# A change to a kernel

A Trainium2 kernel in Tile for eight cores. Each change is traced through the code before it is run; then its result is given, and at the end why.

## The inputs

From the reference program:

~~~python
kernel_name = 'mk_prb_d1_jaxref_r8_b80a78'
~~~

The reference program's inputs, by name, type and shape, before any split over the cores:

~~~text
L0_attn_x: bfloat16 [2, 2048, 128]
L0_attn_W_spin: bfloat16 [128, 128]
L0_attn_b_spin: bfloat16 [128]
L0_attn_W_global: bfloat16 [128, 128]
L0_attn_W_J: bfloat16 [128, 128]
L0_attn_beta: bfloat16 [1]
L0_ffn_Wg: bfloat16 [16, 128]
L0_ffn_bg: bfloat16 [16]
L0_ffn_Wgu: bfloat16 [16, 128, 256]
L0_ffn_bgu: bfloat16 [16, 256]
L0_ffn_Wd: bfloat16 [16, 128, 128]
L0_ffn_bd: bfloat16 [16, 128]
~~~

## The kernel

This version passes the check below. Lines that stand in the diff are not repeated here, as marked.

~~~python
import numpy as np
import ml_dtypes
from concourse import mybir, bass
from concourse.libnrt import logical_to_physical_core_id, PhysicalAddress, get_dma_mask_from_physical
A = mybir.ActivationFunctionType
ALU = mybir.AluOpType
AX = mybir.AxisListType
ET = mybir.EngineType
BF = mybir.dt.bfloat16
F16 = mybir.dt.float16
F32 = mybir.dt.float32
I32 = mybir.dt.int32
U32 = mybir.dt.uint32
U16 = mybir.dt.uint16
def input_shard_spec():
    return {"L0_attn_x": ("core_a", ("core_b", "hbm"), None)}
def consts():
    p = np.arange(128)
    cb = np.zeros((128, 528), np.float32)
    cb[:, 0:128] = np.eye(128)
    cb[:, 128:256] = (p[:, None] < p[None, :])
    cb[:, 256:384] = np.eye(128) - 1.0 / 128
    cb[0:16, 384:400] = np.eye(16)
    cb[16, 384:400] = 1.0
    cb[:, 400:528] = np.tile(64.0 * np.arange(16), 8)[None, :]
    ch = np.zeros((128, 352), np.float32)
    ch[:, 0:128] = (p[:, None] % 16 == p[None, :] % 16)
    ch[:, 128:136] = (p[:, None] // 16 == np.arange(8)[None, :])
    ch[:, 136:152] = np.arange(16)[None, :]
    ch[:, 152:216] = 16.0 * np.arange(64)[None, :]
    ch[:, 216:224] = p[:, None] + 128.0 * np.array([0, 0, 1, 1, 0, 0, 1, 1])[None, :]
    ch[0:16, 224:352] = (np.arange(16)[:, None] == p[None, :] % 16)
    return cb.astype(ml_dtypes.bfloat16), ch.astype(np.float16)
def phys(logical, node4):
    return logical_to_physical_core_id(logical, node4, trn_type="TRN2")
def kernel(tc, ins, outs):
    nc = tc.nc
    x = ins["L0_attn_x"][0]
    out = outs[0]
    cbn, chn = consts()
    cb_d = nc.inline_tensor(cbn, name="cb_d")
    ch_d = nc.inline_tensor(chn, name="ch_d")
    with tc.sbuf_pool(name="sb", bufs=1) as sb, tc.psum_pool(name="ps", bufs=1) as ps:
        def T(shape, dt, name):
            return sb.tile(shape, dt, name=name)
        def PS(shape, dt, tag, bufs, name):
            return ps.tile(shape, dt, name=name, tag=tag, bufs=bufs)
        def M(shape, dt, name):
            return PS(shape, dt, "M", 3, name)
        every = T([128, 2, 8, 256], BF, "every")
        KR = T([128, 3, 512], BF, "KR")
        V = T([128, 4, 512], BF, "V")
        V4 = V[:].rearrange("p s (c h) -> p s c h", c=4)
        xo = T([128, 4, 128], BF, "xo")
        cb = T([128, 528], BF, "cb")
        ch = T([128, 352], F16, "ch")
        ws = T([128, 128], BF, "ws")
        wj = T([128, 128], BF, "wj")
        wgl = T([128, 128], BF, "wgl")
        wgt = T([16, 128], BF, "wgt")
        bcol = T([128, 1], BF, "bcol")
        beta = T([128, 1], BF, "beta")
        bg = T([128, 16], BF, "bg")
        bgu = T([17, 256], BF, "bgu")
# ... lines 65 to 86 stand in the diff
        eh = cb[0:17, 384:400]
        e64 = cb[0:1, 400:528]
        sel = ch[:, 0:128]
        maskc = ch[:, 128:136]
        iota16 = ch[:, 136:152]
# ... lines 92 to 97 stand in the diff
        nc.vector.memset(eps[:], 1e-5)
        nc.scalar.preload_act_table_set("natural_log_exp_and_others")
        dispi = T([128, 130], U16, "dispi")
# ... lines 101 to 393 stand in the diff
~~~

## The check

Each version is built for the chip and then run in the instruction-level simulator with its race detector on. The run must end, and the outputs must be finite and agree with the reference within bounds. A version can fail by a data race, a semaphore race, a deadlock, NaN or inf, wrong values, a read of memory that it has not written, or a refusal by the build. The simulator fills memory that was never written with NaN and refuses most reads of bytes that still belong to an earlier tile. Tile gives a tile its slot at its first write; tiles of one tag take their slots in the order in which the code first writes them, while other ready work may be reordered; a deadlock over slots is found when the kernel is built.

## Change 1, to the kernel above

~~~diff
--- before.py
+++ after.py
@@ -65,22 +65,19 @@
         bd = T([16, 128], BF, "bd")
         Wgu = T([128, 16, 256], BF, "Wgu")
         Wd = T([128, 16, 128], BF, "Wd")
+        Wgu_v = ins["L0_ffn_Wgu"].rearrange("e h f -> h e f")
+        Wd_v = ins["L0_ffn_Wd"].rearrange("e f h -> f e h")
         nc.sync.dma_start(out=xo[:], in_=x.rearrange("(p c) h -> p c h", p=128))
-        nc.sync.dma_start(out=cb[:], in_=cb_d[:, :])
         nc.sync.dma_start(out=wj[:], in_=ins["L0_attn_W_J"][:, :])
         nc.sync.dma_start(out=ws[:], in_=ins["L0_attn_W_spin"][:, :])
+        nc.sync.dma_start(out=cb[:], in_=cb_d[:, :])
         nc.sync.dma_start(out=wgt[:], in_=ins["L0_ffn_Wg"][:, :])
         nc.sync.dma_start(out=bcol[:], in_=ins["L0_attn_b_spin"][:].rearrange("(p o) -> p o", o=1))
         nc.sync.dma_start(out=bg[:], in_=ins["L0_ffn_bg"][:].rearrange("(o e) -> o e", o=1).broadcast_to([128, 16]))
         nc.sync.dma_start(out=ch[:], in_=ch_d[:, :])
-        nc.sync.dma_start(out=Wgu[:], in_=ins["L0_ffn_Wgu"].rearrange("e h f -> h e f"))
         nc.gpsimd.memset(bgu[:], 1.0)
         nc.gpsimd.memset(bgu[:, 0::2], 0.0)
         nc.sync.dma_start(out=bgu[0:16, :], in_=ins["L0_ffn_bgu"][:, :])
-        nc.sync.dma_start(out=Wd[:], in_=ins["L0_ffn_Wd"].rearrange("e f h -> f e h"))
-        nc.sync.dma_start(out=wgl[:], in_=ins["L0_attn_W_global"][:, :])
-        nc.sync.dma_start(out=bd[:], in_=ins["L0_ffn_bd"][:, :])
-        nc.sync.dma_start(out=beta[:], in_=ins["L0_attn_beta"][:].rearrange("(o e) -> o e", o=1).broadcast_to([128, 1]))
         ident = cb[:, 0:128]
         Ut = cb[:, 128:256]
         Cm = cb[:, 256:384]
@@ -92,6 +89,8 @@
         iota16a = ch[:, 152:216]
         tok = ch[:, 216:224]
         rep = ch[0:16, 224:352]
+        warm = T([128, 512], BF, "warm")
+        nc.vector.memset(warm[:], 0.0)
         ones = T([128, 128], BF, "ones")
         nc.vector.memset(ones[:], 1.0)
         eps = T([128, 1], F32, "eps")
@@ -101,293 +100,398 @@
         nc.gpsimd.memset(dispi[:, 128:130], 0)
         combi = T([128, 66], U16, "combi")
         nc.gpsimd.memset(combi[:, 64:66], 0)
-        with tc.collective(replica_groups=[list(range(8))], shared_outs=[every[:], KR[:], V[:]], sems=4) as cc:
-            sem_k, sem_v, sem_a, sem_b = cc.sems
-            bst = T([128, 4, 6], F32, "bst")
-            mv = T([128, 4, 2], F32, "mv")
+        tasks = []
+        def at(t, fn, *a):
+            tasks.append((t, len(tasks), fn, a))
+        D = {}
+        bst = T([128, 4, 6], F32, "bst")
+        mv = T([128, 4, 2], F32, "mv")
+        lo = T([128, 4], F32, "lo")
+        ro = T([128, 4], F32, "ro")
+        xnT = T([128, 512], BF, "xnT")
+        xoT = T([128, 512], BF, "xoT")
+        def warmup(n):
+            w = PS([128, 512], F32, "S", 2, "w")
+            for _ in range(n):
+                nc.tensor.matmul(w[:], warm[:, 0:128], warm[:], start=True, stop=True)
+        def ln_stats():
             for b in range(4):
                 nc.vector.bn_stats(bst[:, b, :], xo[:, b, :])
             for b in range(4):
                 nc.vector.bn_aggr(mv[:, b, :], bst[:, b, :])
-            lo = T([128, 4], F32, "lo")
-            ro = T([128, 4], F32, "ro")
             nc.scalar.activation(lo[:], mv[:, :, 1], A.Ln, bias=eps[:, 0:1])
             nc.scalar.activation(ro[:], lo[:], A.Exp, scale=-0.5)
+            nc.scalar.preload_act_table_set("exp_and_others")
+        def ln_apply():
             for b in range(4):
                 nc.vector.tensor_scalar(V4[:, 0, b, :], xo[:, b, :], mv[:, b, 0:1], ro[:, b:b + 1], ALU.subtract, ALU.mult)
             pt2 = M([128, 512], BF, "pt2")
             for b in range(4):
                 nc.tensor.transpose(pt2[:, b * 128:(b + 1) * 128], V4[:, 0, b, :], ident)
-            xnT = T([128, 512], BF, "xnT")
-            nc.vector.tensor_copy(xnT[:], pt2[:])
+            D["pt2"] = pt2
+        def ln_out():
+            nc.vector.tensor_copy(xnT[:], D["pt2"][:])
             nc.vector.memset(V4[:, 0, :, 0], 1.0)
+        def exchange():
             for arm in tc.SwitchCoreId([ET.Pool], n=256):
                 lgc = arm.logical
                 rk = lgc % 8
                 me = int(arm) % 128
-                for (dst, src, sm) in ((KR, xnT, sem_k), (V, V, sem_v)):
+                for (dst, src, sm) in ((KR, xnT, D["sem_k"]), (V, V, D["sem_v"])):
                     for d in range(1, 4):
                         peer = phys(lgc - rk + (rk // 4) * 4 + (rk + d) % 4, arm.node_id_4)
                         pa_ = PhysicalAddress.from_phys(peer, node_id=arm.node_id_4)
                         o = dst[:, 3 - d, :] if dst is KR else dst[:, 4 - d, :]
                         i = src[:] if dst is KR else src[:, 0, :]
-                        cc.remote_dma(o, i, remote_sem=sm, pid=pa_.pnc, routing_id=pa_.rid,
-                                      dma_engine_mask=get_dma_mask_from_physical(me, peer))
-            cc.wait_inc(sem_k, 48, acquire=[KR[:]])
-            cc.wait_inc(sem_v, 48, acquire=[V[:, 1:4, :]])
+                        D["cc"].remote_dma(o, i, remote_sem=sm, pid=pa_.pnc, routing_id=pa_.rid,
+                                           dma_engine_mask=get_dma_mask_from_physical(me, peer))
+            D["cc"].wait_inc(D["sem_k"], 48, acquire=[KR[:]])
+            D["cc"].wait_inc(D["sem_v"], 48, acquire=[V[:, 1:4, :]])
+            for (o, i) in ((Wgu[:, 0:8, :], Wgu_v[:, 0:8, :]), (Wd[:, 0:8, :], Wd_v[:, 0:8, :]),
+                           (Wgu[:, 8:16, :], Wgu_v[:, 8:16, :]), (Wd[:, 8:16, :], Wd_v[:, 8:16, :])):
+                w = nc.sync.dma_start(out=o, in_=i)
+                tc.add_manual_dep(w.ins, D["vready"].ins.name) if False else None
+            nc.sync.dma_start(out=wgl[:], in_=ins["L0_attn_W_global"][:, :])
+            nc.sync.dma_start(out=bd[:], in_=ins["L0_ffn_bd"][:, :])
+            nc.sync.dma_start(out=beta[:], in_=ins["L0_attn_beta"][:].rearrange("(o e) -> o e", o=1).broadcast_to([128, 1]))
+        at(-1.0, warmup, 6)
+        at(1.1, ln_stats)
+        at(2.9, ln_apply)
+        at(4.0, ln_out)
+        at(4.3, exchange)
+        T1 = T([128, 128], BF, "T1")
+        MT = T([128, 128], BF, "MT")
+        cq = T([128, 1], F32, "cq")
+        wgh = T([128, 16], BF, "wgh")
+        wgo = T([128, 16], BF, "wgo")
+        def prep_q1():
             pw = PS([128, 128], F32, "G", 1, "pw")
             nc.tensor.matmul(pw[:], wj[:], ws[:], start=True, stop=True)
             t10 = T([128, 1], F32, "t10")
-            nc.vector.tensor_copy(t10[:], pw[:, 0:1])
-            T1 = T([128, 128], BF, "T1")
-            nc.vector.tensor_scalar(T1[:], pw[:], t10[:, 0:1], None, ALU.subtract)
+            nc.scalar.mul(t10[:], pw[:, 0:1], -1.0)
+            nc.scalar.activation(T1[:], pw[:], A.Identity, bias=t10[:, 0:1])
+        def prep_q2():
             pw2 = PS([128, 129], F32, "U", 1, "pw2")
             nc.tensor.matmul(pw2[:, 0:128], ws[:], T1[:], start=True, stop=True)
             nc.tensor.matmul(pw2[:, 128:129], T1[:], bcol[:], start=True, stop=True)
-            MT = T([128, 128], BF, "MT")
             nc.scalar.copy(MT[:], pw2[:, 0:128])
-            cq = T([128, 1], F32, "cq")
             nc.scalar.copy(cq[:], pw2[:, 128:129])
+        def raw_T():
             pt = M([128, 512], BF, "pt")
             for b in range(4):
                 nc.tensor.transpose(pt[:, b * 128:(b + 1) * 128], xo[:, b, :], ident)
-            xoT = T([128, 512], BF, "xoT")
-            nc.scalar.copy(xoT[:], pt[:])
+            D["pt"] = pt
+        def raw_out():
+            nc.vector.tensor_copy(xoT[:], D["pt"][:])
+        def prep_g1():
             pgw = PS([128, 16], BF, "G", 1, "pgw")
             nc.tensor.transpose(pgw[:], wgt[:], ident[0:16, 0:16])
             wgT = T([128, 16], BF, "wgT")
             nc.scalar.copy(wgT[:], pgw[:])
             pgc = PS([128, 16], F32, "G", 1, "pgc")
             nc.tensor.matmul(pgc[:], Cm, wgT[:], start=True, stop=True)
-            wgh = T([128, 16], BF, "wgh")
             nc.scalar.copy(wgh[:], pgc[:])
-            wgo = T([128, 16], BF, "wgo")
-            nc.vector.tensor_tensor(wgo[:], pgc[:], wgh[:], op=ALU.subtract)
+            D["pgc"] = pgc
+        def prep_g2():
+            nc.vector.tensor_tensor(wgo[:], D["pgc"][:], wgh[:], op=ALU.subtract)
+        at(1.9, prep_q1)
+        at(2.5, raw_T)
+        at(2.7, prep_q2)
+        at(2.75, prep_g1)
+        at(2.85, raw_out)
+        at(3.3, prep_g2)
+        QT = T([128, 512], BF, "QT")
+        def queries():
+            pq = PS([128, 512], F32, "U", 1, "pq")
+            nc.tensor.matmul(pq[:], MT[:], xnT[:], start=True, stop=True)
+            nc.scalar.activation(QT[:, 0:256], pq[:, 0:256], A.Identity, bias=cq[:, 0:1])
+            nc.scalar.activation(QT[:, 256:512], pq[:, 256:512], A.Identity, bias=cq[:, 0:1])
+        at(4.2, queries)
+        O = PS([128, 512], F32, "O", 1, "O")
+        def keys(c):
+            if c < 4:
+                return xnT[:, c * 128:(c + 1) * 128]
+            return KR[:, c // 4 - 1, (c % 4) * 128:(c % 4 + 1) * 128]
+        def score(hf, u):
+            S = PS([128, 2, 256], F32, "S", 2, "S")
+            for i in range(2):
+                nc.tensor.matmul(S[:, i, :], keys(2 * u + i), QT[:, 256 * hf:256 * hf + 256], start=True, stop=True)
+            e = sb.tile([128, 2, 256], BF, name="e", tag="e", bufs=6)
+            nc.scalar.activation(e[:], S[:], A.Exp, scale=float(1.0 / np.sqrt(128.0)))
+            D["e", hf, u] = e
+        def accum(hf, u):
+            e = D["e", hf, u]
+            for i in range(2):
+                c = 2 * u + i
+                nc.tensor.matmul(O[:, 256 * hf:256 * hf + 256], V4[:, c // 4, c % 4, :], e[:, i, :],
+                                 start=(hf == 0 and c == 0), stop=(c == 15), skip_group_check=True)
+        lg = T([128, 4, 16], F32, "lg")
+        lg2 = T([128, 4, 16], F32, "lg2")
+        m8 = T([128, 4, 8], F32, "m8")
+        i8 = T([128, 4, 8], U32, "i8")
+        oh = T([128, 8, 16], BF, "oh")
+        ohf = oh[:].rearrange("p g e -> p (g e)")
+        oh4 = oh[:].rearrange("p (f g) e -> p f g e", f=2)
+        sl = T([128, 8], I32, "sl")
+        wk = T([128, 4, 2], BF, "wk")
+        wh = T([128, 4, 2], BF, "wh")
+        xg = [T([128, 516], BF, f"xg{q}") for q in range(4)]
+        def logits():
             pl = M([128, 4, 16], F32, "pl")
             for b in range(4):
                 nc.tensor.matmul(pl[:, b, :], xoT[:, b * 128:(b + 1) * 128], wgh[:], start=True, stop=False)
                 nc.tensor.matmul(pl[:, b, :], xoT[:, b * 128:(b + 1) * 128], wgo[:], start=False, stop=True)
-            pq = PS([128, 512], F32, "U", 1, "pq")
-            nc.tensor.matmul(pq[:], MT[:], xnT[:], start=True, stop=True)
-            QT = T([128, 512], BF, "QT")
-            nc.vector.tensor_scalar(QT[:, 0:256], pq[:, 0:256], cq[:, 0:1], None, ALU.add)
-            nc.scalar.activation(QT[:, 256:512], pq[:, 256:512], A.Identity, bias=cq[:, 0:1])
-            O = PS([128, 512], F32, "O", 1, "O")
-            def keys(c):
-                if c < 4:
-                    return xnT[:, c * 128:(c + 1) * 128]
-                return KR[:, c // 4 - 1, (c % 4) * 128:(c % 4 + 1) * 128]
-            def score(hf, u):
-                S = PS([128, 2, 256], F32, "S", 2, "S")
-                for i in range(2):
-                    nc.tensor.matmul(S[:, i, :], keys(2 * u + i), QT[:, 256 * hf:256 * hf + 256], start=True, stop=True)
-                e = sb.tile([128, 2, 256], BF, name="e", tag="e", bufs=6)
-                nc.scalar.activation(e[:], S[:], A.Exp, scale=float(1.0 / np.sqrt(128.0)))
-                return e
-            def accum(hf, u, e):
-                for i in range(2):
-                    c = 2 * u + i
-                    nc.tensor.matmul(O[:, 256 * hf:256 * hf + 256], V4[:, c // 4, c % 4, :], e[:, i, :],
-                                     start=(hf == 0 and c == 0), stop=(c == 15), skip_group_check=True)
-            own = [score(hf, u) for hf in range(2) for u in range(2)]
-            lg = T([128, 4, 16], F32, "lg")
-            nc.vector.tensor_tensor(lg[:], pl[:], ro[:].rearrange("p (b o) -> p b o", o=1).broadcast_to([128, 4, 16]), op=ALU.mult)
-            lg2 = T([128, 4, 16], F32, "lg2")
+            D["pl"] = pl
+        def top2():
+            nc.vector.tensor_tensor(lg[:], D["pl"][:], ro[:].rearrange("p (b o) -> p b o", o=1).broadcast_to([128, 4, 16]), op=ALU.mult)
             nc.vector.tensor_tensor(lg2[:], lg[:], bg[:].rearrange("p (o e) -> p o e", o=1).broadcast_to([128, 4, 16]), op=ALU.add)
-            m8 = T([128, 4, 8], F32, "m8")
-            i8 = T([128, 4, 8], U32, "i8")
             for b in range(4):
                 nc.vector.max(m8[:, b, :], lg2[:, b, :])
             for b in range(4):
                 nc.vector.max_index(i8[:, b, :], m8[:, b, :], lg2[:, b, :])
-            oh = T([128, 8, 16], BF, "oh")
             nc.vector.tensor_tensor(oh[:].rearrange("p (b k) e -> p b k e", k=2),
                                     iota16.rearrange("p (a c e) -> p a c e", a=1, c=1).broadcast_to([128, 4, 2, 16]),
                                     i8[:, :, 0:2].rearrange("p b (k o) -> p b k o", o=1).broadcast_to([128, 4, 2, 16]), op=ALU.is_equal)
-            ohf = oh[:].rearrange("p g e -> p (g e)")
-            oh4 = oh[:].rearrange("p (f g) e -> p f g e", f=2)
-            pp = M([128, 164], F32, "pp")
-            pp4 = pp[:, 0:128].rearrange("p (f g e) -> p f g e", f=2, g=4)
-            cnt = pp[:, 128:160].rearrange("p (f e) -> p f e", f=2)
-            nc.tensor.matmul(pp[:, 0:128], ones[0:1, :], e64, start=True, stop=False)
+        def positions():
+            pp = M([128, 128], F32, "pp")
+            pp4 = pp[:].rearrange("p (f g e) -> p f g e", f=2, g=4)
+            nc.tensor.matmul(pp[:], ones[0:1, :], e64, start=True, stop=False)
             for g in range(3):
                 nc.tensor.matmul(pp4[:, :, g + 1:4, :], ones[:], oh4[:, :, g:g + 1, :].broadcast_to([128, 2, 3 - g, 16]),
                                  start=False, stop=False)
-            nc.tensor.matmul(pp[:, 0:128], Ut, ohf, start=False, stop=True)
+            nc.tensor.matmul(pp[:], Ut, ohf, start=False, stop=True)
             so = T([128, 8, 16], F32, "so")
-            nc.vector.tensor_tensor(so[:], pp[:, 0:128].rearrange("p (g e) -> p g e", g=8), oh[:], op=ALU.mult)
-            sl = T([128, 8], F32, "sl")
-            nc.vector.tensor_reduce(sl[:], so[:], AX.X, ALU.add)
-            sli = T([128, 8], I32, "sli")
-            nc.vector.tensor_copy(sli[:], sl[:])
+            nc.vector.tensor_tensor(so[:], pp[:].rearrange("p (g e) -> p g e", g=8), oh[:], op=ALU.mult)
+            with nc.allow_low_precision("integers"):
+                nc.vector.tensor_reduce(sl[:], so[:], AX.X, ALU.add)
             sbi = T([128, 8], I32, "sbi")
-            nc.vector.tensor_single_scalar(sbi[:], sli[:], 15, ALU.bitwise_and)
+            nc.vector.tensor_single_scalar(sbi[:], sl[:], 15, ALU.bitwise_and)
             sai = T([128, 8], I32, "sai")
-            nc.vector.tensor_single_scalar(sai[:], sli[:], 4080, ALU.bitwise_and)
+            nc.vector.tensor_single_scalar(sai[:], sl[:], 4080, ALU.bitwise_and)
             Bo = T([128, 8, 16], F16, "Bo")
             nc.vector.tensor_tensor(Bo[:], iota16.rearrange("p (o e) -> p o e", o=1).broadcast_to([128, 8, 16]),
                                     sbi[:].rearrange("p (g o) -> p g o", o=1).broadcast_to([128, 8, 16]), op=ALU.is_equal)
             Bt = T([128, 8, 16], F16, "Bt")
+            Ao = T([128, 8, 64], F16, "Ao")
+            pi = M([16, 128], F32, "pi")
             nc.vector.tensor_tensor(Bt[:], Bo[:], tok.rearrange("p (g o) -> p g o", o=1).broadcast_to([128, 8, 16]), op=ALU.mult)
-            Ao = T([128, 8, 64], F16, "Ao")
-            nc.vector.tensor_tensor(Ao[:], iota16a.rearrange("p (o e) -> p o e", o=1).broadcast_to([128, 8, 64]),
-                                    sai[:].rearrange("p (g o) -> p g o", o=1).broadcast_to([128, 8, 64]), op=ALU.is_equal)
-            pi = M([16, 128], F32, "pi")
             for hf in range(2):
+                g4 = slice(4 * hf, 4 * hf + 4)
+                nc.vector.tensor_tensor(Ao[:, g4, :], iota16a.rearrange("p (o e) -> p o e", o=1).broadcast_to([128, 4, 64]),
+                                        sai[:, g4].rearrange("p (g o) -> p g o", o=1).broadcast_to([128, 4, 64]), op=ALU.is_equal)
                 for g in range(4):
                     nc.tensor.matmul(pi[:, 64 * hf:64 * hf + 64], Bt[:, 4 * hf + g, :], Ao[:, 4 * hf + g, :], start=(g == 0), stop=(g == 3))
+            D["pi"] = pi
+        def dispatch():
             pis = T([16, 128], F16, "pis")
-            nc.vector.tensor_copy(pis[:], pi[:])
+            nc.vector.tensor_copy(pis[:], D["pi"][:])
             pr = M([128, 128], F32, "pr")
             nc.tensor.matmul(pr[:], rep, pis[:], start=True, stop=True)
             nc.vector.tensor_scalar(dispi[:, 0:128], pr[:], 255.0, None, ALU.min)
+            for q in range(4):
+                nc.gpsimd.indirect_copy(xg[q][:], xnT[:, 256 * (q // 2):256 * (q // 2) + 256], dispi[:, 32 * q:32 * q + 33], True)
+        def combine_idx():
             cr = T([128, 8, 8], F16, "cr")
             nc.vector.tensor_tensor(cr[:], maskc.rearrange("p (o e) -> p o e", o=1).broadcast_to([128, 8, 8]),
                                     sl[:].rearrange("p (g o) -> p g o", o=1).broadcast_to([128, 8, 8]), op=ALU.mult)
             pc = M([128, 64], F32, "pc")
             nc.tensor.matmul(pc[:], sel, cr[:].rearrange("p g e -> p (g e)"), start=True, stop=True)
             nc.vector.tensor_scalar(combi[:, 0:64], pc[:], 1023.0, None, ALU.min)
-            xg = []
-            for q in range(4):
-                t = T([128, 516], BF, f"xg{q}")
-                nc.gpsimd.indirect_copy(t[:], xnT[:, 256 * (q // 2):256 * (q // 2) + 256], dispi[:, 32 * q:32 * q + 33], True)
-                xg.append(t)
+        def top2_weights():
             dv = T([128, 4], F32, "dv")
             nc.vector.tensor_sub(dv[:], m8[:, :, 0], m8[:, :, 1])
             tw = T([128, 4], F32, "tw")
             nc.scalar.activation(tw[:], dv[:], A.Tanh, scale=0.5)
-            wk = T([128, 4, 2], BF, "wk")
-            nc.vector.tensor_scalar(wk[:, :, 0], tw[:], 0.5, 0.5, ALU.mult, ALU.add)
-            nc.vector.tensor_scalar(wk[:, :, 1], tw[:], -0.5, 0.5, ALU.mult, ALU.add)
-            yT = [T([128, 1024], BF, f"yT{hf}") for hf in range(2)]
-            Gk = [None, None]
-            def experts(hf):
-                for qq in range(2):
-                    e0 = 8 * qq
-                    src = xg[2 * hf + qq]
-                    pg = PS([128, 8, 64], F32, "G", 1, "pg")
-                    pu = PS([128, 8, 64], F32, "U", 1, "pu")
-                    nc.tensor.matmul(pg[:], bgu[0:16, 0::2], eh[0:16, e0:e0 + 8].rearrange("p (j o) -> p j o", o=1).broadcast_to([16, 8, 64]), start=True, stop=False)
-                    for j in range(8):
-                        nc.tensor.matmul(pg[:, j, :], Wgu[:, e0 + j, 0::2], src[:, j * 64:(j + 1) * 64], start=False, stop=(j == 7))
-                    nc.tensor.matmul(pu[:], bgu[:, 1::2], eh[:, e0:e0 + 8].rearrange("p (j o) -> p j o", o=1).broadcast_to([17, 8, 64]), start=True, stop=False)
-                    for j in range(8):
-                        nc.tensor.matmul(pu[:, j, :], Wgu[:, e0 + j, 1::2], src[:, j * 64:(j + 1) * 64], start=False, stop=(j == 7))
-                    pgf = pg[:].rearrange("p j s -> p (j s)")
-                    puf = pu[:].rearrange("p j s -> p (j s)")
-                    t = sb.tile([128, 512], BF, name="t", tag="t", bufs=2)
-                    nc.scalar.activation(t[:], pgf, A.Tanh, scale=0.851)
-                    u = sb.tile([128, 512], BF, name="u", tag="u", bufs=2)
-                    nc.vector.tensor_scalar(u[:], puf, -6.0, 8.0, ALU.max, ALU.min)
-                    gu = sb.tile([128, 512], BF, name="gu", tag="gu", bufs=2)
-                    nc.vector.scalar_tensor_tensor(gu[:], pgf, 7.0, u[:], op0=ALU.min, op1=ALU.mult)
-                    t1 = sb.tile([128, 512], BF, name="t1", tag="t1", bufs=2)
-                    nc.vector.tensor_scalar(t1[:], t[:], 0.5, 0.5, ALU.mult, ALU.add)
-                    h = sb.tile([128, 512], BF, name="h", tag="h", bufs=2)
-                    nc.vector.tensor_tensor(h[:], gu[:], t1[:], op=ALU.mult)
-                    py = M([128, 8, 64], F32, "py")
-                    for j in range(8):
-                        nc.tensor.matmul(py[:, j, :], Wd[:, e0 + j, :], h[:, j * 64:(j + 1) * 64], start=(j == 0), stop=(j == 7), skip_group_check=True)
-                    nc.scalar.copy(yT[hf][:, 512 * qq:512 * qq + 512], py[:].rearrange("p j s -> p (j s)"))
-                G = T([128, 516], BF, f"G{hf}")
-                nc.gpsimd.indirect_copy(G[:], yT[hf][:], combi[:, 32 * hf:32 * hf + 33], True)
-                Gk[hf] = G
-            for i, e in enumerate(own):
-                accum(i // 2, i % 2, e)
-            for u in range(2, 8):
-                accum(0, u, score(0, u))
-            experts(0)
-            wbc = T([128, 2, 512], BF, "wbc")
+            for (w, f) in ((wk, 0.5), (wh, 0.25)):
+                nc.vector.tensor_scalar(w[:, :, 0], tw[:], f, f, ALU.mult, ALU.add)
+                nc.vector.tensor_scalar(w[:, :, 1], tw[:], -f, f, ALU.mult, ALU.add)
+        cwT = T([16, 512], BF, "cwT")
+        wbc = T([128, 2, 512], BF, "wbc")
+        def weights_cw():
             ohw = T([128, 8, 16], BF, "ohw")
             nc.vector.tensor_tensor(ohw[:], oh[:], wk[:].rearrange("p b (k o) -> p (b k) o", o=1).broadcast_to([128, 8, 16]), op=ALU.mult)
             pcw = M([16, 512], F32, "pcw")
             for b in range(4):
                 for k in range(2):
                     nc.tensor.matmul(pcw[:, b * 128:(b + 1) * 128], ohw[:, 2 * b + k, :], ident, start=(k == 0), stop=(k == 1))
-            cwT = T([16, 512], BF, "cwT")
             nc.scalar.copy(cwT[:], pcw[:])
-            for hf in range(2):
-                pb_ = M([128, 512], F32, "pb_")
-                for gg in range(4):
-                    b, k = 2 * hf + gg // 2, gg % 2
-                    nc.tensor.matmul(pb_[:, gg * 128:(gg + 1) * 128], wk[:, b, k:k + 1].broadcast_to([128, 128]), ident, start=True, stop=True)
-                nc.vector.tensor_copy(wbc[:, hf, :], pb_[:])
+        def weights_bc(hf):
+            pb_ = M([128, 512], F32, "pb_")
+            for gg in range(4):
+                b, k = 2 * hf + gg // 2, gg % 2
+                nc.tensor.matmul(pb_[:, gg * 128:(gg + 1) * 128], wh[:, b, k:k + 1].broadcast_to([128, 128]), ident, start=True, stop=True)
+            nc.scalar.copy(wbc[:, hf, :], pb_[:])
+        at(3.5, logits)
+        at(4.1, top2)
+        at(5.6, positions)
+        at(8.2, dispatch)
+        at(8.6, combine_idx)
+        at(8.8, top2_weights)
+        at(9.5, weights_cw)
+        at(10.5, weights_bc, 0)
+        at(11.5, weights_bc, 1)
+        yT = [T([128, 1024], BF, f"yT{hf}") for hf in range(2)]
+        Gk = [T([128, 516], BF, f"G{hf}") for hf in range(2)]
+        def ex_gu(q):
+            e0 = 8 * (q % 2)
+            src = xg[q]
+            pg = PS([128, 8, 64], F32, "G", 1, "pg")
+            pu = PS([128, 8, 64], F32, "U", 1, "pu")
+            nc.tensor.matmul(pu[:], bgu[:, 1::2], eh[:, e0:e0 + 8].rearrange("p (j o) -> p j o", o=1).broadcast_to([17, 8, 64]), start=True, stop=False)
+            nc.tensor.matmul(pg[:], bgu[0:16, 0::2], eh[0:16, e0:e0 + 8].rearrange("p (j o) -> p j o", o=1).broadcast_to([16, 8, 64]), start=True, stop=False)
+            for j in range(8):
+                nc.tensor.matmul(pu[:, j, :], Wgu[:, e0 + j, 1::2], src[:, j * 64:(j + 1) * 64], start=False, stop=(j == 7))
+            for j in range(8):
+                nc.tensor.matmul(pg[:, j, :], Wgu[:, e0 + j, 0::2], src[:, j * 64:(j + 1) * 64], start=False, stop=(j == 7))
+            D["pg", q] = pg[:].rearrange("p j s -> p (j s)")
+            D["pu", q] = pu[:].rearrange("p j s -> p (j s)")
+        def ex_act(q):
+            t = sb.tile([128, 512], BF, name="t", tag="t", bufs=2)
+            nc.scalar.activation(t[:], D["pg", q], A.Tanh, scale=0.851)
+            D["t", q] = t
+        def ex_dve(q):
+            u = sb.tile([128, 512], BF, name="u", tag="u", bufs=2)
+            nc.vector.tensor_scalar(u[:], D["pu", q], -6.0, 8.0, ALU.max, ALU.min)
+            gu = sb.tile([128, 512], BF, name="gu", tag="gu", bufs=2)
+            nc.vector.scalar_tensor_tensor(gu[:], D["pg", q], 7.0, u[:], op0=ALU.min, op1=ALU.mult)
+            h = sb.tile([128, 512], BF, name="h", tag="h", bufs=2)
+            nc.vector.tensor_tensor(h[:], gu[:], D["t", q][:], op=ALU.mult)
+            D["gu", q] = gu
+            D["h", q] = h
+        def ex_y(q):
+            e0 = 8 * (q % 2)
+            py = M([128, 8, 64], F32, "py")
+            for (n, src) in enumerate((D["gu", q], D["h", q])):
+                for j in range(8):
+                    nc.tensor.matmul(py[:, j, :], Wd[:, e0 + j, :], src[:, j * 64:(j + 1) * 64],
+                                     start=(n == 0 and j == 0), stop=(n == 1), skip_group_check=True)
+            nc.scalar.copy(yT[q // 2][:, 512 * (q % 2):512 * (q % 2) + 512], py[:].rearrange("p j s -> p (j s)"))
+        def ex_gather(hf):
+            nc.gpsimd.indirect_copy(Gk[hf][:], yT[hf][:], combi[:, 32 * hf:32 * hf + 33], True)
+        for q in range(4):
+            t0 = 10.0 + 1.6 * q
+            at(t0, ex_gu, q)
+            at(t0 + 0.9, ex_act, q)
+            at(t0 + 1.0, ex_dve, q)
+            at(t0 + 2.6, ex_y, q)
+            if q % 2:
+                at(t0 + 3.3, ex_gather, q // 2)
+        wT = T([128, 256], BF, "wT")
+        wscT = wT[:, 0:128]
+        wglT = wT[:, 128:256]
+        base = T([128, 4, 128], F32, "base")
+        betaf = T([128, 1], F32, "betaf")
+        wsc = T([128, 128], BF, "wsc")
+        smc = T([128, 1], BF, "smc")
+        def prep_w1():
             ws0 = T([128, 1], F32, "ws0")
-            nc.vector.tensor_copy(ws0[:], ws[:, 0:1])
-            wsc = T([128, 128], BF, "wsc")
-            nc.vector.tensor_scalar(wsc[:], ws[:], ws0[:, 0:1], None, ALU.subtract)
+            nc.gpsimd.tensor_copy(ws0[:], ws[:, 0:1])
+            nc.gpsimd.tensor_scalar(wsc[:], ws[:], ws0[:, 0:1], None, ALU.subtract)
+        def prep_w2():
             pws = M([128, 256], BF, "pws")
             nc.tensor.transpose(pws[:, 0:128], wsc[:], ident)
             nc.tensor.transpose(pws[:, 128:256], wgl[:], ident)
-            wT = T([128, 256], BF, "wT")
             nc.vector.tensor_copy(wT[:], pws[:])
-            wscT = wT[:, 0:128]
-            wglT = wT[:, 128:256]
+        def mean1():
             pm = M([128, 1], F32, "pm")
             for c in range(16):
                 nc.tensor.matmul(pm[:], V4[:, c // 4, c % 4, :], ones[:, 0:1], start=(c == 0), stop=(c == 15))
             mcol = T([128, 1], BF, "mcol")
-            nc.vector.tensor_scalar(mcol[:], pm[:], 1.0 / 2048.0, None, ALU.mult)
+            nc.scalar.mul(mcol[:], pm[:], 1.0 / 2048.0)
+            D["mcol"] = mcol
+        def mean2():
             pm2 = M([128, 1], F32, "pm2")
-            nc.tensor.matmul(pm2[:], wscT, mcol[:], start=True, stop=True)
-            smc = T([128, 1], BF, "smc")
+            nc.tensor.matmul(pm2[:], wscT, D["mcol"][:], start=True, stop=True)
             nc.vector.tensor_tensor(smc[:], pm2[:], bcol[:], op=ALU.add)
+        def mean3():
             pm3 = M([1, 128], F32, "pm3")
-            nc.tensor.matmul(pm3[:], smc[:], wglT, start=True, stop=False)
+            nc.tensor.matmul(pm3[:], bcol[:], ident, start=True, stop=False)
             nc.tensor.matmul(pm3[:], bcol[:], ident, start=False, stop=False)
-            nc.tensor.matmul(pm3[:], bcol[:], ident, start=False, stop=True)
+            nc.tensor.matmul(pm3[:], smc[:], wglT, start=False, stop=True)
             grow = T([1, 128], BF, "grow")
-            nc.vector.tensor_copy(grow[:], pm3[:])
+            nc.scalar.copy(grow[:], pm3[:])
+            D["grow"] = grow
+        def mean4():
             pbs = M([128, 4, 128], F32, "pbs")
-            nc.tensor.matmul(pbs[:], ones[0:1, :], grow[:].rearrange("p (o h) -> p o h", o=1).broadcast_to([1, 4, 128]), start=True, stop=False)
-            for b in range(4):
-                nc.tensor.matmul(pbs[:, b, :], xnT[:, b * 128:(b + 1) * 128], wscT, start=False, stop=(b == 3))
-            base = T([128, 4, 128], F32, "base")
-            nc.vector.tensor_copy(base[:], pbs[:])
-            betaf = T([128, 1], F32, "betaf")
-            nc.vector.tensor_copy(betaf[:], beta[:])
-            ov = out.rearrange("b n h -> (b n h)").rearrange("(r p f q) -> p f r q", r=8, p=128, f=2)
-            def finish_half(hf, sem):
-                OT = T([128, 256], BF, f"OT{hf}")
-                nc.vector.tensor_copy(OT[:], O[:, 256 * hf:256 * hf + 256])
-                pa = M([128, 258], F32, "pa")
-                for bl in range(2):
-                    nc.tensor.matmul(pa[:, 256 + bl:257 + bl], OT[:, bl * 128:(bl + 1) * 128], ident[:, 0:1], start=(bl == 0), stop=True, skip_group_check=True)
-                for bl in range(2):
-                    nc.tensor.matmul(pa[:, bl * 128:(bl + 1) * 128], OT[:, bl * 128:(bl + 1) * 128], wscT, start=False, stop=True, skip_group_check=True)
-                rd = T([128, 2], F32, f"rd{hf}")
-                nc.vector.reciprocal(rd[:], pa[:, 256:258])
-                ag = T([128, 2, 128], F32, f"ag{hf}")
-                for bl in range(2):
-                    nc.vector.scalar_tensor_tensor(ag[:, bl, :], pa[:, bl * 128:(bl + 1) * 128], rd[:, bl:bl + 1], base[:, 2 * hf + bl, :], op0=ALU.mult, op1=ALU.add)
-                th = T([128, 256], F32, f"th{hf}")
-                nc.scalar.activation(th[:], ag[:].rearrange("p b h -> p (b h)"), A.Tanh, scale=betaf[:, 0:1])
-                Gw = T([128, 512], BF, f"Gw{hf}")
-                nc.vector.tensor_tensor(Gw[:], Gk[hf][:, 0:512], wbc[:, hf, :], op=ALU.mult)
-                R = M([128, 2, 128], F32, "R")
-                for bl in range(2):
-                    b = 2 * hf + bl
-                    nc.tensor.matmul(R[:, bl, :], xoT[:, b * 128:(b + 1) * 128], ident, start=(bl == 0), stop=False, skip_group_check=True)
-                    nc.tensor.matmul(R[:, bl, :], cwT[:, b * 128:(b + 1) * 128], bd[:], start=False, stop=True, skip_group_check=True)
-                for bl in range(2):
-                    for k in range(2):
-                        nc.tensor.matmul(R[:, bl, :], Gw[:, (2 * bl + k) * 128:(2 * bl + k + 1) * 128], ident, start=False, stop=(k == 1), skip_group_check=True)
-                nc.vector.tensor_tensor(every[:, hf, 0, :], R[:].rearrange("p b h -> p (b h)"), th[:], op=ALU.add)
-                for arm in tc.SwitchCoreId([ET.Pool, ET.SP], n=256):
-                    lgc = arm.logical
-                    rk = lgc % 8
-                    me = int(arm) % 128
-                    zero = phys(lgc - rk, arm.node_id_4)
-                    if rk == 0:
-                        cc.wait_inc(sem, sum(bin(get_dma_mask_from_physical(phys(lgc + r, arm.node_id_4), zero)).count("1")
-                                             for r in range(1, 8)), acquire=[every[:, hf, 1:8, :]])
-                        nc.sync.dma_start(out=ov[:, hf, :, :], in_=every[:, hf, :, :])
-                    else:
-                        pa_ = PhysicalAddress.from_phys(zero, node_id=arm.node_id_4)
-                        cc.remote_dma(every[:, hf, rk, :], every[:, hf, 0, :], remote_sem=sem, pid=pa_.pnc, routing_id=pa_.rid,
-                                      dma_engine_mask=get_dma_mask_from_physical(me, zero))
-            finish_half(0, sem_a)
-            for u in range(2, 8):
-                accum(1, u, score(1, u))
-            experts(1)
-            finish_half(1, sem_b)
+            for b in range(4):
+                nc.tensor.matmul(pbs[:, b, :], xnT[:, b * 128:(b + 1) * 128], wscT, start=(b == 0), stop=False, skip_group_check=True)
+            nc.tensor.matmul(pbs[:], ones[0:1, :], D["grow"][:].rearrange("p (o h) -> p o h", o=1).broadcast_to([1, 4, 128]), start=False, stop=True, skip_group_check=True)
+            nc.scalar.copy(base[:], pbs[:])
+            nc.gpsimd.tensor_copy(betaf[:], beta[:])
+        at(5.0, prep_w1)
+        at(9.9, prep_w2)
+        at(10.6, mean1)
+        at(11.2, mean2)
+        at(11.8, mean3)
+        at(12.4, mean4)
+        ov = out.rearrange("b n h -> (b n h)").rearrange("(r p f q) -> p f r q", r=8, p=128, f=2)
+        def fin_attn(hf):
+            OT = T([128, 256], BF, f"OT{hf}")
+            nc.scalar.copy(OT[:], O[:, 256 * hf:256 * hf + 256])
+            pa = M([128, 258], F32, "pa")
+            for bl in range(2):
+                nc.tensor.matmul(pa[:, 256 + bl:257 + bl], OT[:, bl * 128:(bl + 1) * 128], ident[:, 0:1], start=(bl == 0), stop=True, skip_group_check=True)
+            for bl in range(2):
+                nc.tensor.matmul(pa[:, bl * 128:(bl + 1) * 128], OT[:, bl * 128:(bl + 1) * 128], wscT, start=False, stop=True, skip_group_check=True)
+            rd = T([128, 2], F32, f"rd{hf}")
+            nc.vector.reciprocal(rd[:], pa[:, 256:258])
+            ag = T([128, 2, 128], F32, f"ag{hf}")
+            for bl in range(2):
+                nc.vector.scalar_tensor_tensor(ag[:, bl, :], pa[:, bl * 128:(bl + 1) * 128], rd[:, bl:bl + 1], base[:, 2 * hf + bl, :], op0=ALU.mult, op1=ALU.add)
+            th = T([128, 256], F32, f"th{hf}")
+            nc.scalar.activation(th[:], ag[:].rearrange("p b h -> p (b h)"), A.Tanh, scale=betaf[:, 0:1])
+            D["th", hf] = th
+        def fin_moe(hf):
+            R = M([128, 2, 128], F32, "R")
+            for bl in range(2):
+                b = 2 * hf + bl
+                nc.tensor.matmul(R[:, bl, :], xoT[:, b * 128:(b + 1) * 128], ident, start=(bl == 0), stop=False, skip_group_check=True)
+                nc.tensor.matmul(R[:, bl, :], cwT[:, b * 128:(b + 1) * 128], bd[:], start=False, stop=False, skip_group_check=True)
+            Gw = T([128, 512], BF, f"Gw{hf}")
+            nc.vector.tensor_tensor(Gw[:], Gk[hf][:, 0:512], wbc[:, hf, :], op=ALU.mult)
+            for bl in range(2):
+                for k in range(2):
+                    nc.tensor.matmul(R[:, bl, :], Gw[:, (2 * bl + k) * 128:(2 * bl + k + 1) * 128], ident, start=False, stop=(k == 1), skip_group_check=True)
+            nc.vector.tensor_tensor(every[:, hf, 0, :], R[:].rearrange("p b h -> p (b h)"), D["th", hf][:], op=ALU.add)
+        def send(hf):
+            sem = D["sem_a"] if hf == 0 else D["sem_b"]
+            cc = D["cc"]
+            for arm in tc.SwitchCoreId([ET.Pool, ET.SP], n=256):
+                lgc = arm.logical
+                rk = lgc % 8
+                me = int(arm) % 128
+                zero = phys(lgc - rk, arm.node_id_4)
+                if rk == 0:
+                    cc.wait_inc(sem, sum(bin(get_dma_mask_from_physical(phys(lgc + r, arm.node_id_4), zero)).count("1")
+                                         for r in range(1, 8)), acquire=[every[:, hf, 1:8, :]])
+                    nc.sync.dma_start(out=ov[:, hf, :, :], in_=every[:, hf, :, :])
+                else:
+                    pa_ = PhysicalAddress.from_phys(zero, node_id=arm.node_id_4)
+                    cc.remote_dma(every[:, hf, rk, :], every[:, hf, 0, :], remote_sem=sem, pid=pa_.pnc, routing_id=pa_.rid,
+                                  dma_engine_mask=get_dma_mask_from_physical(me, zero))
+        at(5.4, score, 0, 0)
+        at(5.41, score, 0, 1)
+        at(6.0, score, 1, 0)
+        at(6.3, score, 1, 1)
+        at(6.8, accum, 0, 0)
+        at(7.0, accum, 0, 1)
+        at(7.2, score, 0, 2)
+        at(7.5, accum, 1, 0)
+        at(7.7, score, 0, 3)
+        at(7.9, accum, 1, 1)
+        for i, (hf, u) in enumerate([(hf, u) for hf in range(2) for u in range(2, 8)]):
+            if i >= 2:
+                at(7.2 + 0.55 * i + 0.3, score, hf, u)
+            at(7.2 + 0.55 * i + 0.9, accum, hf, u)
+        at(14.5, fin_attn, 0)
+        at(17.3, fin_attn, 1)
+        at(16.9, fin_moe, 0)
+        at(17.0, send, 0)
+        at(20.2, fin_moe, 1)
+        at(20.3, send, 1)
+        with tc.collective(replica_groups=[list(range(8))], shared_outs=[every[:], KR[:], V[:]], sems=4) as cc:
+            D["cc"] = cc
+            D["sem_k"], D["sem_v"], D["sem_a"], D["sem_b"] = cc.sems
+            with tc.manual_schedule(engines={ET.PE, ET.Activation, ET.DVE}):
+                for (_, _, fn, a) in sorted(tasks, key=lambda k: k[:2]):
+                    fn(*a)
~~~

### Trace

1. Hunks, in order.
   - Loads: `cb` is issued after `wj` and `ws`. The loads of `Wgu`, `Wd`, `wgl`, `bd`, `beta` leave the head. `Wgu_v` and `Wd_v` are views.
   - `warm` [128,512] BF is added with a memset.
   - The body becomes functions queued by `at(t, ...)` and run in sorted order inside `tc.manual_schedule(engines={ET.PE, ET.Activation, ET.DVE})`.
   - LN, exchange, query and gate preparation: several DVE operations move to ACT, and a second `preload_act_table_set` appears.
   - Routing: `sl` becomes I32, `sli` goes, `pp` shrinks to 128 columns, `Ao` is split by half, and `wh` is new.
   - Experts: `t1` goes, `ex_y` sums two products, and the `pg` and `pu` order changes.
   - Tail: `prep_w1` and `betaf` move to Pool. `pm3` and `pbs` are reordered. `fin_attn`, `fin_moe` and `send` are split apart.

2. Order of tasks after the sort: warmup, ln_stats 1.1, prep_q1 1.9, raw_T 2.5, prep_q2 2.7, prep_g1 2.75, raw_out 2.85, ln_apply 2.9, prep_g2 3.3, logits 3.5, ln_out 4.0, top2 4.1, queries 4.2, exchange 4.3, prep_w1 5.0, scores (0,0) and (0,1), positions 5.6, scores (1,0) and (1,1), accum (0,0) 6.8 and onward. Then dispatch 8.2, combine_idx 8.6, top2_weights 8.8, weights_cw 9.5, prep_w2 9.9, ex_gu(0) 10.0, weights_bc(0) 10.5, mean1 10.6, ..., fin_attn(0) 14.5, ex_gather(0) 14.9, fin_moe(0) 16.9, send(0) 17.0, fin_attn(1) 17.3, ex_y(3) 17.4, ex_gather(1) 18.1, fin_moe(1) 20.2, send(1) 20.3.

3. Does any task read before its writer has been traced? `logits` needs `xoT` (2.85), `wgh` (2.75) and `wgo` (3.3). `queries` needs `xnT` (4.0), `MT` and `cq` (2.7). `top2` needs `ro` (1.1). `weights_bc` needs `wh` (8.8). `mean4` needs `wscT` (9.9), `grow` (11.8) and `beta`, whose DMA is in `exchange`. `fin_attn(0)` needs `base` (12.4). `fin_moe(0)` needs `cwT` (9.5), `bd` (4.3), `Gk[0]` (14.9) and `D["th", 0]` (14.5). `ex_gu(0)` needs `Wgu[:, 0:8]` from `exchange` and `xg[0]` from 8.2. All are earlier, and every key of `D` is set before use. `D["vready"]` is never set, but `... if False else None` evaluates only the `None`.

4. PSUM banks: G 1, U 1, O 1, S 2, M 3 make 8, the whole of PSUM. Can a fixed engine order deadlock on a slot?
   - M: `pt` ends at 2.85, `pt2` at 4.0, `pl` at 4.1. The fourth tile, `pp`, starts at 5.6 and `pi` follows in the same task. `pi` ends at 8.2 in `pis`, before `pr`. Each later M tile is consumed inside its own task. At most three are live.
   - G: `pw`, `pgw`, then `pgc`, which ends at 3.3. `pg` of q=0 is written at 10.0 and last read at 11.0. q=1 runs 11.6 to 12.6, q=2 13.2 to 14.2, q=3 14.8 to 15.8.
   - U: `pw2` ends at 2.7, `pq` at 4.2, then `pu` follows the same spans as `pg`.
   - S: `w` has no reader, so only its matmuls hold it. Each `S` ends in its own `score`.
   Every slot is freed by earlier instructions in that order, so an in-order PE, ACT and DVE can proceed.

5. SBUF rings. `e` has six slots: four scores stand before accum (0,0) at 6.8. Score (0,2) at 7.2 is the fifth and (0,3) at 7.7 the sixth, with two or three already consumed. For i=2 the score is at 8.6 and the accum at 9.2; for i=11, 13.55 and 14.15, so about two are live. `gu` and `h` have two: q=2 at 14.2 reuses q=0's slot, freed by `ex_y(0)` at 12.6. q=3 at 15.8 reuses q=1's, freed by `ex_y(1)` at 14.2. The tie between `ex_y(0)` and `ex_dve(1)` at 12.6 is harmless either way.

6. Accumulation bits in `O`. `start=(hf == 0 and c == 0)` falls on accum (0,0), the first matmul traced into `O`. By the Trainium skill's PSUM page that clears the whole bank's bits, so the first hf=1 matmul at columns 256:512 overwrites and later ones add. PE order is fixed, so no other start intervenes. Last hf=0 accum is 10.85 and last hf=1 is 14.15, both before `fin_attn(0)` reads the bank at 14.5.

7. `ex_y`: `start=(n == 0 and j == 0)`. Trip n=0, j=0 clears the bank; j=1..7 find clear bits and overwrite their 64 columns; n=1, j=0..7 add. The result is Wd·(gu + gu·t), twice the old Wd·gu·(0.5t+0.5). `wh` is 0.25 ± 0.25·tw, half of `wk`, and `wbc` is built from `wh`. The bias path `cwT` still uses `wk`. The factors cancel.

8. `pbs`: b=0 starts and clears, b=1..3 overwrite clear columns, then the `ones` matmul adds over all 512 columns with `start=False`. Correct. `pm3` is the same sum in another order. `pi`: the hf=1 start clears bits of hf=0's finished columns, whose data stays. `S` and `pw2` hold complete single-matmul groups, so a second start costs nothing.

9. `sl` as I32: `tensor_reduce` adds one nonzero integer of at most about 64·15 plus a count in F32, which is exact, and it stands under `nc.allow_low_precision("integers")`. The masks 15 and 4080 then read `sl` directly. `cr` multiplies a F16 mask by I32 into F16. Is that exact? Integers are exact to 2048 in F16; overflow past 1023 is clipped by `min` as before. An I32 operand beside F16 already occurs in `Bo`. `Ao` for each half is written before its four matmuls.

10. Operands on moved engines. `nc.gpsimd.tensor_copy(ws0...)`, `nc.gpsimd.tensor_scalar(wsc...)` and `betaf` touch SBUF only, so Pool's lack of PSUM access is not met. The `scalar.copy` and `scalar.activation` calls read PSUM and write SBUF, which ACT may do. `T1` adds `t10`, which is minus column 0 of `pw`, as a [128,1] F32 bias, so column 0 is still exactly zero. Every two-input DVE operation here starts at partition 0, so the quadrant warning does not apply.

11. Activation tables. Ln and its Exp precede `preload_act_table_set("exp_and_others")` in a fixed ACT order. What follows is Exp, Tanh, Identity and Copy. The Trainium skill puts exp, tanh and the cheap functions in that set.

12. Exchange and semaphores. `xnT` and `V[:, 0, :]` are final at `ln_out` (4.0): the transposes read `V4[:, 0]` before the memset of column 0, an overlap on one tile that Tile tracks. Three sends per semaphore match the wait of 48 as before. The `acquire` of `KR` and `V[:, 1:4, :]` is traced ahead of score (0,2) and accum (0,2).
   Can Pool block in a cycle? `exchange` on any core needs its own LN for the sends and the peers' LN for the arrivals. `send(0)` on rank 0 waits for sends that depend on no later action of rank 0, and `ex_gather(1)` may sit behind it. No cycle. `sem_a` and `sem_b` stay separate.

13. `Wgu` and `Wd` are loaded in halves [0:8] and [8:16]; q%2 selects e0=0 or 8, so both halves are written before use. `bgu` memsets precede its DMA as before. `warm` is memset before the collective and read only by `warmup`.

14. Weighing. No reader lacks a writer, and neither PSUM slots nor accumulation bits break. The riskiest new access is the two-pass accumulation in `py` with one start, opened by `start=(n == 0 and j == 0)` on a full bank. The rest of the risk lies in the builder's handling of `manual_schedule` around the core switches and of the I32 reduction. The expected result is a pass.

Verdict before the run: it passes the check (chance of passing: 80 in 100).

### Result

The version passed the check.

## Why change 1 passed

A near version read memory that it had not written, or went out of bounds:

~~~text
concourse.bass_interp.WorkerFailure: Worker process crashed during simulation: 1 (exit code 1), 2 (exit code 1), 3 (exit code 1), 4 (exit code 1), 5 (exit code 1), 6 (exit code 1), 7 (exit code 1), 8 (exit code 1)
Worker 1 raised RuntimeError: Attempt to read data for sbuf tensor base_171 (id: 59) accessed memory that's uninitialized
(The other workers' errors are in this exception's `raised`, and on stderr.)
~~~

From that version to this one:

~~~diff
--- before.py
+++ after.py
@@ -420,9 +420,9 @@
             nc.gpsimd.tensor_copy(betaf[:], beta[:])
         at(5.0, prep_w1)
-        at(12.0, prep_w2)
-        at(12.2, mean1)
-        at(12.6, mean2)
-        at(13.0, mean3)
-        at(13.4, mean4)
+        at(9.9, prep_w2)
+        at(10.6, mean1)
+        at(11.2, mean2)
+        at(11.8, mean3)
+        at(12.4, mean4)
         ov = out.rearrange("b n h -> (b n h)").rearrange("(r p f q) -> p f r q", r=8, p=128, f=2)
         def fin_attn(hf):
@@ -484,5 +484,5 @@
                 at(7.2 + 0.55 * i + 0.3, score, hf, u)
             at(7.2 + 0.55 * i + 0.9, accum, hf, u)
-        at(12.9, fin_attn, 0)
+        at(14.5, fin_attn, 0)
         at(17.3, fin_attn, 1)
         at(16.9, fin_moe, 0)
~~~

The version holds because every task is traced after the tasks that write what it reads. The tasks run in the order of the numbers given to `at`, so a wrong number can put a reader ahead of its writer in the program itself. No semaphore can then help, because no earlier write exists for the read to wait on.

The place that broke in the near version is `base`. `mean4` writes it with `nc.scalar.copy(base[:], pbs[:])`, and `fin_attn` reads `base[:, 2 * hf + bl, :]`. Here `at(12.4, mean4)` stands before `at(14.5, fin_attn, 0)`. The chain feeding it is in order as well: `prep_w2` 9.9, `mean1` 10.6, `mean2` 11.2, `mean3` 11.8.

The near version had `at(12.9, fin_attn, 0)` ahead of `at(13.4, mean4)`, so the read of `base` was emitted before its only writer. The message names that tensor: `base_171` "accessed memory that's uninitialized". `wscT` was already written there, at 12.0, and the last hf=0 `accum` is at 10.85, so what that order left unwritten is what `mean4` alone writes: `base` and `betaf`. `fin_attn` reads `base` first, and `betaf` only in the Tanh after it.

The rule that a read sees only writes traced before it comes from the task code together with the message. The near order's effect on a chip is not run.

The trace in hindsight. Step 3 decided it: "`base` (12.4)" set against `fin_attn(0)` at 14.5 is the pair the near version had reversed.

Step 12 is false in "`send(0)` on rank 0 waits for sends" with "`ex_gather(1)` may sit behind it". `cc.wait_inc` here executes nothing and holds no engine; later accesses to `every[:, hf, 1:8, :]`, here the output `nc.sync.dma_start`, wait for the count. Its finding of no cycle stands.

Step 14 misplaces the weight in "The riskiest new access is the two-pass accumulation in `py`": step 7 had already shown that access to be sound, and the near run broke at the read of `base`. Its doubts about `manual_schedule` around the core switches and the I32 reduction were guesses about the builder. The result settles both for this build and simulation.

To carry over. When straight-line code becomes tasks sorted by hand-given times, check for each tile that the writer's time comes before its first reader's, the late ones such as `base` included.
